# A change to a kernel

A Trainium2 kernel in raw Bass. Each change is traced through the code before it is run; then its result is given, and at the end why.

## The inputs

From the reference program:

~~~python
kernel_name = 'mk_conv_preact_d1_conv_nhwc384_r2_fe2ccc'
_drawn_inputs = setup_inputs
def setup_inputs(seed: int=0):
    np.random.seed(seed)
    _w = jnp.asarray
    def _rec_inputs():
        import jax
        import jax.numpy as jnp
        _gk = jax.random.key(seed)
        x = -0.0001204 + 0.9999 * jax.random.normal(jax.random.fold_in(_gk, 1), (8, 56, 88, 192), jnp.float32)
        return x
    x = _rec_inputs()
    def _L0_conv_setup():
        import jax, jax.numpy as jnp
        import numpy as np
        WH, WW = (7, 11)
        NUM_HEADS = 8
        key = jax.random.key(seed)
        ks = jax.random.split(key, 5)
        B, H, W, C = (8, 56, 88, 192)
        x = jax.random.normal(ks[0], (B, H, W, C), dtype=jnp.float32)
        s = 1.0 / np.sqrt(C)
        qkv_w = jax.random.normal(ks[1], (C, 3 * C), dtype=jnp.float32) * s
        qkv_b = jax.random.normal(ks[2], (3 * C,), dtype=jnp.float32) * 0.02
        proj_w = jax.random.normal(ks[3], (C, C), dtype=jnp.float32) * s
        proj_b = jax.random.normal(ks[4], (C,), dtype=jnp.float32) * 0.02
        return {'x': x, 'qkv_w': qkv_w, 'qkv_b': qkv_b, 'proj_w': proj_w, 'proj_b': proj_b}
    _L0_conv_all = _L0_conv_setup()
    _L0_conv_in = {k: v for k, v in _L0_conv_all.items() if k in ('qkv_w', 'qkv_b', 'proj_w', 'proj_b')}
    del _L0_conv_all
    return {'x': x, 'L0_conv_qkv_w': _L0_conv_in['qkv_w'], 'L0_conv_qkv_b': _L0_conv_in['qkv_b'], 'L0_conv_proj_w': _L0_conv_in['proj_w'], 'L0_conv_proj_b': _L0_conv_in['proj_b']}
def setup_inputs(seed=0):
    import zlib
    import numpy as np
    out = dict(_drawn_inputs(seed))
    spreads = {}
    factors = {'L0_conv_qkv_b': 2.72, 'L0_conv_proj_b': 2.989}
    for name, (base, spread) in spreads.items():
        noise = np.random.default_rng([zlib.crc32(name.encode()), seed]).standard_normal(out[name].shape)
        drawn = base * np.exp(spread * noise) if base else spread * noise
        out[name] = jnp.asarray(drawn.astype(out[name].dtype))
    for name, factor in factors.items():
        out[name] = (out[name] * factor).astype(out[name].dtype)
    return out
~~~

## The kernel

This version passes the check below. Parts that the changes do not touch are left out, as marked.

~~~python
import math
from contextlib import ExitStack
import concourse.bass as bass
from concourse import mybir
F32 = mybir.dt.float32
F16 = mybir.dt.float16
BF16 = mybir.dt.bfloat16
ALU = mybir.AluOpType
ACT = mybir.ActivationFunctionType
AXIS = mybir.AxisListType
RMAX = bass.bass_isa.ReduceOp.max
BATCH, HEIGHT, WIDTH, CH = 8, 56, 88, 192
WIN_H, WIN_W = 7, 11
TOK = WIN_H * WIN_W
TOKE = TOK + 1
HEADS, HD = 8, 24
GROUPS, GCH = 32, 6
EPS = 1e-5
NWC = WIDTH // WIN_W
STRIPS = 2
ROWS = STRIPS * WIN_H
PART = ROWS * NWC
BLOCKS = BATCH * HEIGHT // ROWS
BLOCKS_IMG = HEIGHT // ROWS
WINS = STRIPS * NWC
PAIRS = WINS // 2
N_PAIRS = BLOCKS * PAIRS
PAIRS_IMG = BLOCKS_IMG * PAIRS
TILES = WIN_W
COLS = WINS * TOK
CA, CB = 128, CH - 128
ROW_G, NG, NJ = 32, 4, 2
AUG = HD + 1
FULL = 128
PAD = FULL - TOK
NUM = 4 * TOK
HALF = 2 * WIN_W
N_PART = HALF * GCH // 2
SAMPLES = 4 * PART
DEN_P, DEN_F = 44, 28
STEP_TILES = [(0, 2), (2, 2), (4, 2), (6, 1), (7, 1), (8, 1), (9, 1), (10, 1)]
PIECES = [(0, 4), (4, 3), (7, 2), (9, 2)]
STAT_PIECES = [(0, 6), (6, 5)]
X_LEAD = PAIRS + 2
SPLIT_LEAD = X_LEAD + 1
NORM_LEAD = SPLIT_LEAD + 1
AV_LAG = 1
NUM_LAG = 2
INV_LAG = 4
BACK_LAG = 5
O_LAG = 8
P_LAG = PAIRS + O_LAG
FIRST, END = -NORM_LEAD, N_PAIRS + P_LAG
V_BUFS, NUM_BUFS, DEN_BUFS, INV_BUFS, ROW_BUFS = 4, 8, 4, 4, 8
AUG_ONE = 32768.0
MARGIN = 4.0
BIAS_ROOM = 64.0
LOG_SHIFT = math.log(64.0)
A_HI, B_HI2, A_LO, B_LO1 = range(4)
STAT = 512 - 4 * GROUPS
HI2, LO, ONE = CH, CH + CB, 2 * CH + CB
def exists(index, limit=N_PAIRS):
    return 0 <= index < limit
# ... lines 64 to 79 left out
def window_attention(nc, x, qkv_w, qkv_b, proj_w, proj_b, out):
    x_rows = x.rearrange("b (s r) (w c) d -> (b s) (r w) (c d)", r=ROWS, c=WIN_W)
    x_blk = x.rearrange("b (s r) (w c) d -> (b s) w r (c d)", r=ROWS, c=WIN_W)
    out_blk = out.rearrange("b (s r) (w c) d -> (b s) w r (c d)", r=ROWS, c=WIN_W)
    den_dram = nc.dram_tensor("den_dram", (ROW_BUFS, NG, NUM), F32, kind="Internal").ap()
    with ExitStack() as ctx:
        def sb(name, shape, dt=F32):
            return ctx.enter_context(nc.sbuf_tensor(name, shape, dt))
        def sem(name):
            return ctx.enter_context(nc.semaphore(name))
        ident = sb("ident", [128, 128])
        ident16 = sb("ident16", [128, 128], F16)
        ident_aug = sb("ident_aug", [TOK, TOK], BF16)
        ones = sb("ones", [128, 128])
        wA, wB, wB_lo = sb("wA", [CA, 3 * CH]), sb("wB", [128, 3 * CH]), sb("wB_lo", [128, 3 * CH])
        bias_in, bias_lo = sb("bias_in", [128, 3 * CH]), sb("bias_lo", [128, 3 * CH])
        p32 = sb("p32", [128, NJ, CH])
        W = ("hiA", "loA", "B", "Bb")
        wqk = {k: sb(f"wqk_{k}", [128, 4, NG, ROW_G], F16) for k in W}
        wv = {k: sb(f"wv_{k}", [128, CH], F16) for k in W}
        wp_hi, wp_lo = sb("wp_hi", [128, NJ, CH], F16), sb("wp_lo", [128, NJ, CH], F16)
        bp, bp_hi, bp_lo = sb("bp", [128, CH]), sb("bp_hi", [1, CH], F16), sb("bp_lo", [1, CH], F16)
        big_parts, big_own, big = sb("big_parts", [128, 4, 3]), sb("big_own", [128, 4]), sb("big", [128, 4])
        big_inv, bp_big, scale_inv = sb("big_inv", [128, 4]), sb("bp_big", [128, 1]), sb("scale_inv", [128, 1])
        exp_scale, out_scale, exp_shift = sb("exp_scale", [128, 1]), sb("out_scale", [128, 1]), sb("exp_shift", [128, 1])
        x_stat = [sb(f"x_stat{h}", [PART, HALF, CH]) for h in range(2)]
        stat6 = [sb(f"stat6_{p}", [PART, 2, GROUPS, 6]) for p in range(2)]
        mean_all, rstd_all = sb("mean_all", [PART, BATCH * GROUPS]), sb("rstd_all", [PART, BATCH * GROUPS])
        st_sum, st_var, half_power = sb("st_sum", [PART, GROUPS]), sb("st_var", [PART, GROUPS]), sb("half_power", [PART, GROUPS])
        st_root, newton = sb("st_root", [PART, GROUPS]), sb("newton", [PART, GROUPS])
        st_dev, st_sq = sb("st_dev", [PART, 2, GROUPS, 2]), sb("st_sq", [PART, 2, GROUPS, 2])
        x_norm = [sb(f"x_norm{p}", [PART, TILES, CH]) for p in range(2)]
        x_split = [sb(f"x_split{p}", [PART, TILES, 4 * CA], F16) for p in range(2)]
# ... lines 113 to 129 left out
        ps_s = ctx.enter_context(nc.psum_tensor("ps_s", [128, NG, 512], F32))
        ps_q = ctx.enter_context(nc.psum_tensor("ps_q", [128, 512], F32))
        ps_k = ctx.enter_context(nc.psum_tensor("ps_k", [128, 512], F32))
        ps_a = ctx.enter_context(nc.psum_tensor("ps_a", [128, 512], F32))
        ps_b = ctx.enter_context(nc.psum_tensor("ps_b", [128, 512], F32))
        ps_k16 = ps_k[:, :].bitcast(F16)
        pe_scores, pe_scoresT, pe_max = sem("pe_scores"), sem("pe_scoresT"), sem("pe_max_added")
        pe_q, pe_k, pe_v = sem("pe_q"), sem("pe_k"), sem("pe_v")
        pe_av, pe_proj, pe_xT = sem("pe_av"), sem("pe_proj"), sem("pe_xT")
        act_k, act_exp, act_xT, act_v = sem("act_k"), sem("act_exp"), sem("act_xT"), sem("act_v")
        act_num, act_oT, act_x = sem("act_num"), sem("act_oT"), sem("act_x")
        dve_max, dve_q_hi, dve_q, dve_k = sem("dve_max"), sem("dve_q_hi"), sem("dve_q"), sem("dve_k")
        dve_inv, dve_out = sem("dve_inv"), sem("dve_out")
        pool_o, pool_oT, pool_x = sem("pool_o"), sem("pool_oT"), sem("pool_x")
        dve_centred0, dve_norm0, pool_dup = sem("dve_centred0"), sem("dve_norm0"), sem("pool_dup")
        pool_centred, pool_norm = sem("pool_centred"), sem("pool_norm")
        dma_den = [sem(f"dma_den{p}") for p in range(DEN_BUFS)]
        dma_inv = [sem(f"dma_inv{p}") for p in range(DEN_BUFS)]
# ... lines 148 to 150 left out
        dma_out = [[sem(f"dma_out{p}_{k}") for k in range(len(PIECES))] for p in range(2)]
        dma_stat = [sem(f"dma_stat{p}") for p in range(2)]
        dma_w, dma_rows, dma_bias = sem("dma_w"), sem("dma_rows"), sem("dma_bias")
        pool_const, setup_w, weights_big = sem("pool_const"), sem("setup_w"), sem("weights_big")
        setup_chain, stat_read, stat_dev = sem("setup_chain"), sem("stat_read"), sem("stat_dev")
        pe_mean, pe_var, stat_var, pool_root = sem("pe_mean"), sem("pe_var"), sem("stat_var"), sem("pool_root")
        stats_done = sem("stats_done")
        def reach(eng, semaphore, count):
            if count > 0:
                eng.wait_ge(semaphore, count)
        def parity(s):
            return (s // PAIRS) % 2
        def piece(buf, k):
            t0, n = PIECES[k]
            return buf[:, t0:t0 + n, :].rearrange("p c d -> p (c d)")
        def piece_of(rows, c, k):
            t0, n = PIECES[k]
            return rows[c, :, :, t0 * CH:(t0 + n) * CH]
        def stat_landed(g):
            return 16 * (2 * min(g + 1, 2) + 4 * max(g - 1, 0))
        def x_step(bufs, s):
            t0, n = STEP_TILES[s % PAIRS]
            return bufs[parity(s)][:, t0:t0 + n, :]
        def xT_tokens(buf, c):
            return xT[buf][:, :, 0:COLS].rearrange("p k (v c r) -> p k v c r", v=WINS, c=WIN_W)[:, :, :, c, :]
        def xT_psum(c):
            at = 4 * c * PART
            return ps_k16[:, at:at + 4 * PART].rearrange("p (k v r) -> p k v r", k=4, v=WINS)
        def oT_tokens(t, s):
            at = (s % PAIRS) * 2 * WIN_H
            return t[parity(s)][:, :, :, at:at + 2 * WIN_H].rearrange("p j c t -> p (j c) t")
        def y_bank(r):
            return ps_q if r >= N_PAIRS - PAIRS and r % 2 else ps_b
        def by_column(t):
            return t[:, 0:NUM].rearrange("p (a t) -> p a t", t=2 * WIN_H)
# ... lines 186 to 189 left out
        def of_image(table, g):
            return table[:, g * GROUPS:(g + 1) * GROUPS]
        block = ctx.enter_context(nc.Block())
        @block.sync
        def _(sp):
            sp.wait_ge(pool_const, 3)
            p_rows = proj_w.rearrange("(j g d) c -> g d j c", g=NG, d=HD)
            for g in range(NG):
                sp.dma_start(p32[ROW_G * g:ROW_G * g + HD, :, :], p_rows[g, :, :, :]).then_inc(dma_rows, 16)
            b_row = qkv_b.rearrange("(a c) -> a c", a=1)
            for row in (CB, CB + ROW_G):
                sp.dma_start(bias_in[row:row + 1, :], b_row).then_inc(dma_rows, 16)
            sp.wait_ge(setup_w, 1)
            sp.dma_start(wp_hi[HD:HD + 1, 0, :], bp_hi[:, :]).then_inc(dma_bias, 16)
            sp.dma_start(wp_hi[ROW_G + HD:ROW_G + HD + 1, 0, :], bp_lo[:, :]).then_inc(dma_bias, 16)
            for i in range(FIRST, END):
                p = i - NUM_LAG
                if exists(p):
                    sp.wait_ge(act_num, p + 1)
                    reach(sp, dve_inv, p - DEN_BUFS + 1)
                    sp.dma_start(den[p % DEN_BUFS][:, :], num[p % NUM_BUFS][HD:128:ROW_G, :]).then_inc(dma_den[p % DEN_BUFS], 16)
                d = i - INV_LAG
                if exists(d):
                    sp.wait_ge(dve_inv, d + 1)
                    reach(sp, pool_o, d - ROW_BUFS + 1)
                    sp.dma_start(den_dram[d % ROW_BUFS, :, :].rearrange("g (a e) -> (g a) e", e=DEN_F), inv[d % DEN_BUFS][:, :])\
                        .then_inc(dma_inv[d % DEN_BUFS], 16)
                b = i - BACK_LAG
                if exists(b):
                    sp.wait_ge(dma_inv[b % DEN_BUFS], 16 * (b // DEN_BUFS + 1))
                    reach(sp, pool_o, b - INV_BUFS + 1)
                    for g in range(NG):
                        sp.dma_start(inv_all[b % INV_BUFS][ROW_G * g:ROW_G * (g + 1), :],
                                     den_dram[b % ROW_BUFS, g:g + 1, :].broadcast_to([ROW_G, NUM]))\
                            .then_inc(dma_inv_all[b % INV_BUFS], 16)
                c, r = divmod(i - 5, PAIRS)
                if r % 2 == 0 and 0 <= c < BLOCKS:
                    k = r // 2
                    reach(sp, dma_out[c % 2][k], 16 * (c // 2))
                    sp.dma_start(piece(y_blk[c % 2], k), piece_of(x_blk, c, k)).then_inc(dma_y[c % 2][k], 16)
                for h in range(2):
                    g, r = divmod(i + 67 - 16 * h, PAIRS_IMG)
                    if r % 3 == 0 and r <= 9 and 2 <= g < BATCH:
                        n, k = divmod(r // 3, 2)
                        t0, tiles = STAT_PIECES[k]
                        sp.wait_ge(stat_read, 2 * g + h - 1)
                        sp.dma_start(x_stat[h][:, n * TILES + t0:n * TILES + t0 + tiles, :].rearrange("p c d -> p (c d)"),
                                     x_rows[g * BLOCKS_IMG + 2 * h + n, :, t0 * CH:(t0 + tiles) * CH]).then_inc(dma_stat[h], 16)
            for p in range(2):
                for k in range(len(PIECES)):
                    sp.wait_ge(dma_out[p][k], 16 * (BLOCKS // 2))
        @block.gpsimd
        def _(pool):
# ... lines 243 to 251 left out
                nc.gpsimd.memset(x_split[p][:, :, ONE:], 1.0)
            pool.wait_ge(weights_big, 1)
            nc.gpsimd.partition_all_reduce(big[:, :], big_own[:, :], 128, RMAX).then_inc(weights_big, 1)
            def root(g):
                pool.wait_ge(stat_var, g + 1)
                nc.gpsimd.tensor_tensor(st_root[:, :], st_var[:, :], half_power[:, :], ALU.pow).then_inc(pool_root, 1)
            root(0)
            def of_group(table, g, n):
                return of_image(table, g).unsqueeze(1).unsqueeze(3).broadcast_to([PART, n, GROUPS, GCH])
            for i in range(FIRST, END):
# ... lines 262 to 276 left out
                    pool.wait_ge(pool_centred, n - PAIRS + 1)
                    nc.gpsimd.tensor_tensor(x4, x4, of_group(rstd_all, g, tiles), ALU.mult).then_inc(pool_norm, 1)
                x_s = i + SPLIT_LEAD
                if exists(x_s):
                    pool.wait_ge(act_x, x_s + 1)
                    xs = x_step(x_split, x_s)
                    nc.gpsimd.tensor_copy(xs[:, :, HI2:LO], xs[:, :, CA:CH])
# ... lines 284 to 291 left out
                    root(g)
        @block.scalar
        def _(act):
            nc.scalar.dma_start(wA[:, :], qkv_w[0:CA, :]).then_inc(dma_w, 16)
            nc.scalar.dma_start(wB[0:CB, :], qkv_w[CA:CH, :]).then_inc(dma_w, 16)
            nc.scalar.dma_start(wB[CB:128, :], qkv_w[CA:CH, :]).then_inc(dma_w, 16)
            nc.scalar.dma_start(bp[:, :], proj_b.rearrange("(a c) -> a c", a=1).broadcast_to([128, CH])).then_inc(dma_w, 16)
            def load_half(g, h):
                reach(act, stat_read, 2 * g + h - 1)
                for n in range(2):
                    nc.scalar.dma_start(x_stat[h][:, n * TILES:(n + 1) * TILES, :].rearrange("p c d -> p (c d)"),
                                        x_rows[g * BLOCKS_IMG + 2 * h + n, :, :], max_dma_last_dim=2112)\
                        .then_inc(dma_stat[h], 16)
            def load_x(c, k):
                reach(act, pool_x, PAIRS * (c - 2) + 2 * k + 2)
                nc.scalar.dma_start(piece(x_norm[c % 2], k), piece_of(x_blk, c, k)).then_inc(dma_x[c % 2][k], 16)
            def store_y(c, k):
                act.wait_ge(dve_out, PAIRS * c + 2 * k + 2)
                nc.scalar.dma_start(piece_of(out_blk, c, k), piece(y_blk[c % 2], k)).then_inc(dma_out[c % 2][k], 16)
            for h in range(2):
                load_half(0, h)
            for c in range(2):
                for k in range(len(PIECES)):
                    load_x(c, k)
            load_half(1, 0)
            load_half(1, 1)
            for i in range(FIRST, END):
                p = i - NUM_LAG
                if exists(p):
# ... lines 321 to 324 left out
                if exists(x_s):
                    act.wait_ge(pe_xT, x_s + 1)
                    t0, n = STEP_TILES[x_s % PAIRS]
                    for c in range(n):
                        last = nc.scalar.activation(xT_tokens(parity(x_s), t0 + c), xT_psum(c), ACT.Copy)
                    last.then_inc(act_xT, 1)
                x_s = i + SPLIT_LEAD
                if exists(x_s):
                    if x_s < PAIRS:
                        act.wait_ge(dve_norm0, 1)
                    else:
                        act.wait_ge(pool_norm, x_s - PAIRS + 1)
                    nc.scalar.activation(x_step(x_split, x_s)[:, :, 0:CH], x_step(x_norm, x_s), ACT.Copy)\
# ... lines 338 to 351 left out
                    reach(act, pe_proj, o // PAIRS * PAIRS - PAIRS)
                    nc.scalar.activation(oT_tokens(oT_hi, o), by_column(o32[o % 2]), ACT.Copy).then_inc(act_oT, 1)
                if exists(i):
                    act.wait_ge(pe_scoresT, i + 1)
                    reach(act, pe_av, i - 1)
                    nc.scalar.activation(probs[i % 2][:, :, :].rearrange("p g (a n) -> p g a n", a=4), scores(),
                                         ACT.Exp, bias=exp_shift[0:TOK, :], scale=exp_scale[0:TOK, :])\
# ... lines 359 to 367 left out
        def _(dve):
            chained = [0]
            def link(instruction):
                chained[0] += 1
                instruction.then_inc(setup_chain, 1)
                dve.wait_ge(setup_chain, chained[0])
            tt, ts, copy = nc.vector.tensor_tensor, nc.vector.tensor_scalar, nc.vector.tensor_copy
            memset = nc.vector.memset
            def group_stats(g, h, n):
                if n == 0:
                    dve.wait_ge(dma_stat[h], stat_landed(g))
                last = nc.vector.bn_stats(stat6[g % 2][:, h, n, :], x_stat[h][:, :, GCH * n:GCH * (n + 1)])
                if n == GROUPS - 1:
                    last.then_inc(stat_read, 1)
# ... lines 382 to 403 left out
                link(nc.vector.tensor_reduce(st_sum[:, :], sums, AXIS.XY, ALU.add))
                ts(st_var[:, :], st_sum[:, :], 1.0 / (SAMPLES * N_PART), EPS, ALU.mult, ALU.add).then_inc(stat_var, 1)
            def newton_step(g):
                dve.wait_ge(pool_root, g + 1)
                dve.wait_ge(stat_var, g + 1)
                link(tt(newton[:, :], st_root[:, :], st_root[:, :], ALU.mult))
                link(tt(newton[:, :], newton[:, :], st_var[:, :], ALU.mult))
            def newton_root(g):
                link(ts(newton[:, :], newton[:, :], -0.5, 1.5, ALU.mult, ALU.add))
                tt(of_image(rstd_all, g), st_root[:, :], newton[:, :], ALU.mult).then_inc(stats_done, 1)
# ... lines 414 to 422 left out
            for p in range(2):
                memset(xT[p][:, :, COLS:], 0.0)
            link(memset(big_parts[:, :, :], 0.0))
            def magnitude(kind, n, t):
                return nc.vector.tensor_reduce(big_parts[:, kind, n:n + 1], t, AXIS.X, ALU.max, apply_absolute_value=True)
            dve.wait_ge(dma_w, 4 * 16)
            dve.wait_ge(dma_rows, 6 * 16)
# ... lines 430 to 438 left out
            link(nc.vector.tensor_reduce(big_own[:, :], big_parts[:, :, :], AXIS.X, ALU.max))
            link(ts(big_own[:, :], big_own[:, :], 1e-30, None, ALU.max))
            ts(big_own[:, 0:2], big_own[:, 0:2], MARGIN, None, ALU.mult).then_inc(weights_big, 1)
            for h in range(2):
                for n in range(GROUPS):
                    group_stats(0, h, n)
            mean(0)
            deviations(0)
            square(0)
            second_moments(0)
            variance(0)
            newton_step(0)
            newton_root(0)
            for k in range(len(PIECES)):
                dve.wait_ge(dma_x[0][k], 16)
            dve.wait_ge(stats_done, 1)
            x4 = x_norm[0][:, :, :].rearrange("p c (g k) -> p c g k", k=GCH)
            def of_group(table):
                return of_image(table, 0).unsqueeze(1).unsqueeze(3).broadcast_to([PART, TILES, GROUPS, GCH])
            tt(x4, x4, of_group(mean_all), ALU.subtract).then_inc(dve_centred0, 1)
            dve.wait_ge(dve_centred0, 1)
            tt(x4, x4, of_group(rstd_all), ALU.mult).then_inc(dve_norm0, 1)
            dve.wait_ge(weights_big, 2)
            link(nc.vector.reciprocal(scale_inv[:, :], big[:, 2:3]))
            link(ts(bp_big[:, :], bp_big[:, :], 1.0 / BIAS_ROOM, None, ALU.mult))
            link(tt(bp_big[:, :], bp_big[:, :], scale_inv[:, :], ALU.mult))
            link(tt(big[:, 3:4], big[:, 3:4], bp_big[:, :], ALU.max))
            link(tt(out_scale[:, :], big[:, 2:3], big[:, 3:4], ALU.mult))
            link(nc.vector.reciprocal(scale_inv[:, :], out_scale[:, :]))
            link(ts(bp[:, :], bp[:, :], scale_inv[:, :], None, ALU.mult))
            link(copy(bp_hi[:, :], bp[0:1, :]))
            link(tt(bp_lo[:, :], bp[0:1, :], bp_hi[:, :], ALU.subtract))
            link(nc.vector.reciprocal(big_inv[:, :], big[:, :]))
            link(tt(exp_scale[:, :], big[:, 0:1], big[:, 1:2], ALU.mult))
            link(ts(exp_scale[:, :], exp_scale[:, :], float(HD) ** -0.5, None, ALU.mult))
            for kind in range(3):
                cols = slice(kind * CH, (kind + 1) * CH)
                for w in (wA, wB, bias_in):
                    last = ts(w[:, cols], w[:, cols], big_inv[:, kind:kind + 1], None, ALU.mult)
            link(ts(p32[:, :, :], p32[:, :, :], big_inv[:, 3:4], None, ALU.mult))
            def spread(t, rows=slice(0, 128)):
                return t[rows, :, :, :].rearrange("p a g e -> p (a g) e")[:, :, 0:HD]
            def by_head(w, rows=slice(0, 128)):
                return w[rows, 0:2 * CH].rearrange("p (h d) -> p h d", d=HD)
            top, low, r64, r96 = slice(0, CB), slice(CB, 128), slice(CB, CB + ROW_G), slice(CB + ROW_G, 128)
            v = slice(2 * CH, 3 * CH)
            copy(spread(wqk["hiA"]), by_head(wA))
            copy(wv["hiA"][:, :], wA[:, v])
            copy(spread(wqk["Bb"]), by_head(wB))
            copy(wv["Bb"][:, :], wB[:, v])
            copy(wp_hi[:, :, :], p32[:, :, :])
            copy(spread(wqk["B"], top), by_head(wB, top))
            link(copy(wv["B"][top, :], wB[top, v]))
            tt(spread(wqk["loA"]), by_head(wA), spread(wqk["hiA"]), ALU.subtract)
            tt(wv["loA"][:, :], wA[:, v], wv["hiA"][:, :], ALU.subtract)
            tt(wp_lo[:, :, :], p32[:, :, :], wp_hi[:, :, :], ALU.subtract).then_inc(setup_w, 1)
            tt(spread(wqk["B"], low), by_head(wB, low), spread(wqk["Bb"], low), ALU.subtract)
            link(tt(wv["B"][low, :], wB[low, v], wv["Bb"][low, :], ALU.subtract))
            copy(spread(wqk["Bb"], low), by_head(bias_in, low))
            link(copy(wv["Bb"][low, :], bias_in[low, v]))
            tt(bias_lo[r96, 0:2 * CH].rearrange("p (h d) -> p h d", d=HD), by_head(bias_in, r96), spread(wqk["Bb"], r96), ALU.subtract)
            link(tt(bias_lo[r96, v], bias_in[r96, v], wv["Bb"][r96, :], ALU.subtract))
            copy(spread(wqk["Bb"], r96), by_head(bias_lo, r96))
            copy(wv["Bb"][r96, :], bias_lo[r96, v])
            link(memset(wqk["Bb"][CB:CB + 1, 2:4, :, HD:HD + 1], AUG_ONE))
            dve.wait_ge(pool_const, 6)
            copy(ident16[:, :], ident[:, :])
            ts(ident_aug[:, :], ident[0:TOK, 0:TOK], 1.0 / AUG_ONE, None, ALU.mult).then_inc(setup_w, 1)
            for i in range(FIRST, END):
                if exists(i):
                    dve.wait_ge(pe_scores, i + 1)
# ... lines 510 to 553 left out
        def _(pe):
# ... lines 555 to 563 left out
            pe.wait_ge(pool_const, 6)
            means(0, True)
            squares(0, True)
            pe.wait_ge(setup_w, 2)
            pe.wait_ge(dma_bias, 2 * 16)
            reach(pe, stat_var, 1)
            def products(dst, pairs, first=True):
                for n, (lhsT, rhs) in enumerate(pairs):
                    last = mm(dst, lhsT, rhs, start=first and n == 0, stop=n == len(pairs) - 1, skip_group_check=True)
                return last
            PASSES = ((A_HI, "hiA"), (A_HI, "loA"), (A_LO, "hiA"), (B_HI2, "B"), (B_LO1, "Bb"))
            def qk_projection(bank, which, j, s):
                at = 2 * (s % PAIRS) * TOK
                dst = bank[:, 2 * j * TOKE:2 * (j + 1) * TOKE].rearrange("p (w n) -> p w n", w=2)[:, :, 0:TOK]
                return products(dst, [(wqk[w][:, 2 * which + j, :, :].rearrange("p g e -> p (g e)"),
                                       xT[parity(s)][:, c, at:at + 2 * TOK]) for c, w in PASSES], first=j == 0)
# ... lines 580 to 614 left out
            for i in range(FIRST, END):
# ... lines 616 to 625 left out
                                          skip_group_check=True)
                    last.then_inc(pe_scores, 1)
                r = i - P_LAG
                if exists(r):
                    reach(pe, dve_out, r if r <= N_PAIRS - PAIRS else r - 1)
                    if r == N_PAIRS - PAIRS + 1:
                        pe.wait_ge(dve_q, N_PAIRS)
# ... lines 633 to 635 left out
                        last = project(y_bank(r), r, c)
                    last.then_inc(pe_proj, 1)
                v = i + 1
                if exists(v):
                    reach(pe, act_xT, min(v // PAIRS * PAIRS + PAIRS, N_PAIRS))
                    reach(pe, act_num, i - NUM_LAG + 1)
                    reach(pe, act_v, v)
                    v_projection(v).then_inc(pe_v, 1)
                k = i + 1
                if exists(k):
                    pe.wait_ge(act_xT, min(i + X_LEAD, N_PAIRS))
                    reach(pe, dve_k, k)
                    qk_projection(ps_k, 1, 0, k)
                    qk_projection(ps_k, 1, 1, k).then_inc(pe_k, 1)
                if exists(i):
                    pe.wait_ge(dve_max, i + 1)
                    for w in range(2):
                        for j in range(NJ):
                            at = (2 * j + w) * TOKE
                            last = mm(ps_q[:, at:at + TOK], neg_max[:, 2 * w + j, :, :].rearrange("p g e -> p (g e)"),
                                      ident_aug[:, :], start=False, stop=True, skip_group_check=True)
                    last.then_inc(pe_max, 1)
                    pe.wait_ge(dve_k, i + 1)
                    transposed_scores(i, ((k_hi[i % 2], q_hi), (k_lo[i % 2], q_hi)), True)
                if exists(i):
                    pe.wait_ge(dve_q, i + 1)
# ... lines 662 to 671 left out
                x_s = i + X_LEAD
                if exists(x_s):
                    reach(pe, dve_k, i + 2)
                    reach(pe, act_xT, x_s)
                    pe.wait_ge(pool_x, x_s + 1)
                    t0, n = STEP_TILES[x_s % PAIRS]
                    for c in range(n):
                        for chunk in range(4):
                            at = (4 * c + chunk) * PART
                            last = nc.tensor.transpose(ps_k16[:, at:at + PART],
                                                       x_split[parity(x_s)][:, t0 + c, chunk * CA:(chunk + 1) * CA],
                                                       ident16[0:PART, 0:PART])
                    last.then_inc(pe_xT, 1)
# ... lines 685 to 691 left out
def kernel(x, L0_conv_qkv_w, L0_conv_qkv_b, L0_conv_proj_w, L0_conv_proj_b):
# ... lines 693 to 698 left out
    args = [nc.dram_tensor(name, a.shape, mybir.dt.from_np(a.dtype), kind="ExternalInput").ap()
            for name, a in arrays.items()]
    out = nc.dram_tensor("out", (BATCH, HEIGHT, WIDTH, CH), F32, kind="ExternalOutput").ap()
# ... lines 702 to 705 left out
~~~

## The check

Each version is built for the chip and then run in the instruction-level simulator with its race detector on. The run must end, and the outputs must be finite and agree with the reference within bounds. A version can fail by a data race, a semaphore race, a deadlock, NaN or inf, wrong values, a read of memory that it has not written, or a refusal by the build. The simulator fills memory that was never written with NaN and refuses most reads of bytes that still belong to an earlier tile.

## Change 1, to the kernel above

~~~diff
--- before.py
+++ after.py
@@ -92,7 +92,7 @@
         ident_aug = sb("ident_aug", [TOK, TOK], BF16)
         ones = sb("ones", [128, 128])
         wA, wB, wB_lo = sb("wA", [CA, 3 * CH]), sb("wB", [128, 3 * CH]), sb("wB_lo", [128, 3 * CH])
-        bias_in, bias_lo = sb("bias_in", [128, 3 * CH]), sb("bias_lo", [128, 3 * CH])
+        bias_in = sb("bias_in", [128, 3 * CH])
         p32 = sb("p32", [128, NJ, CH])
         W = ("hiA", "loA", "B", "Bb")
         wqk = {k: sb(f"wqk_{k}", [128, 4, NG, ROW_G], F16) for k in W}
@@ -106,7 +106,7 @@
         stat6 = [sb(f"stat6_{p}", [PART, 2, GROUPS, 6]) for p in range(2)]
         mean_all, rstd_all = sb("mean_all", [PART, BATCH * GROUPS]), sb("rstd_all", [PART, BATCH * GROUPS])
         st_sum, st_var, half_power = sb("st_sum", [PART, GROUPS]), sb("st_var", [PART, GROUPS]), sb("half_power", [PART, GROUPS])
-        st_root, newton = sb("st_root", [PART, GROUPS]), sb("newton", [PART, GROUPS])
+        st_root, st_log, newton = sb("st_root", [PART, GROUPS]), sb("st_log", [PART, GROUPS]), sb("newton", [PART, GROUPS])
         st_dev, st_sq = sb("st_dev", [PART, 2, GROUPS, 2]), sb("st_sq", [PART, 2, GROUPS, 2])
         x_norm = [sb(f"x_norm{p}", [PART, TILES, CH]) for p in range(2)]
         x_split = [sb(f"x_split{p}", [PART, TILES, 4 * CA], F16) for p in range(2)]
@@ -132,7 +132,7 @@
         ps_k = ctx.enter_context(nc.psum_tensor("ps_k", [128, 512], F32))
         ps_a = ctx.enter_context(nc.psum_tensor("ps_a", [128, 512], F32))
         ps_b = ctx.enter_context(nc.psum_tensor("ps_b", [128, 512], F32))
-        ps_k16 = ps_k[:, :].bitcast(F16)
+        ps_k16, ps_b16 = ps_k[:, :].bitcast(F16), ps_b[:, :].bitcast(F16)
         pe_scores, pe_scoresT, pe_max = sem("pe_scores"), sem("pe_scoresT"), sem("pe_max_added")
         pe_q, pe_k, pe_v = sem("pe_q"), sem("pe_k"), sem("pe_v")
         pe_av, pe_proj, pe_xT = sem("pe_av"), sem("pe_proj"), sem("pe_xT")
@@ -141,7 +141,9 @@
         dve_max, dve_q_hi, dve_q, dve_k = sem("dve_max"), sem("dve_q_hi"), sem("dve_q"), sem("dve_k")
         dve_inv, dve_out = sem("dve_inv"), sem("dve_out")
         pool_o, pool_oT, pool_x = sem("pool_o"), sem("pool_oT"), sem("pool_x")
-        dve_centred0, dve_norm0, pool_dup = sem("dve_centred0"), sem("dve_norm0"), sem("pool_dup")
+        dve_centred0, dve_norm0, dve_x0 = sem("dve_centred0"), sem("dve_norm0"), sem("dve_x0")
+        dve_scales, dve_bp, act_scaled, act_w, act_wp = sem("dve_scales"), sem("dve_bp"), sem("act_scaled"), sem("act_w"), sem("act_wp")
+        act_log, act_root, pool_w, pool_wp, dve_const = sem("act_log"), sem("act_root"), sem("pool_w"), sem("pool_wp"), sem("dve_const")
         pool_centred, pool_norm = sem("pool_centred"), sem("pool_norm")
         dma_den = [sem(f"dma_den{p}") for p in range(DEN_BUFS)]
         dma_inv = [sem(f"dma_inv{p}") for p in range(DEN_BUFS)]
@@ -151,7 +153,7 @@
         dma_out = [[sem(f"dma_out{p}_{k}") for k in range(len(PIECES))] for p in range(2)]
         dma_stat = [sem(f"dma_stat{p}") for p in range(2)]
         dma_w, dma_rows, dma_bias = sem("dma_w"), sem("dma_rows"), sem("dma_bias")
-        pool_const, setup_w, weights_big = sem("pool_const"), sem("setup_w"), sem("weights_big")
+        pool_const, weights_big = sem("pool_const"), sem("weights_big")
         setup_chain, stat_read, stat_dev = sem("setup_chain"), sem("stat_read"), sem("stat_dev")
         pe_mean, pe_var, stat_var, pool_root = sem("pe_mean"), sem("pe_var"), sem("stat_var"), sem("pool_root")
         stats_done = sem("stats_done")
@@ -173,9 +175,11 @@
             return bufs[parity(s)][:, t0:t0 + n, :]
         def xT_tokens(buf, c):
             return xT[buf][:, :, 0:COLS].rearrange("p k (v c r) -> p k v c r", v=WINS, c=WIN_W)[:, :, :, c, :]
-        def xT_psum(c):
+        def x_bank(s):
+            return ps_b16 if s < PAIRS and s % 2 else ps_k16
+        def xT_psum(bank, c):
             at = 4 * c * PART
-            return ps_k16[:, at:at + 4 * PART].rearrange("p (k v r) -> p k v r", k=4, v=WINS)
+            return bank[:, at:at + 4 * PART].rearrange("p (k v r) -> p k v r", k=4, v=WINS)
         def oT_tokens(t, s):
             at = (s % PAIRS) * 2 * WIN_H
             return t[parity(s)][:, :, :, at:at + 2 * WIN_H].rearrange("p j c t -> p (j c) t")
@@ -192,14 +196,24 @@
         block = ctx.enter_context(nc.Block())
         @block.sync
         def _(sp):
-            sp.wait_ge(pool_const, 3)
+            sp.dma_start(wA[:, :], qkv_w[0:CA, :]).then_inc(dma_w, 16)
+            sp.dma_start(wB[0:CB, :], qkv_w[CA:CH, :]).then_inc(dma_w, 16)
+            sp.dma_start(wB[CB:128, :], qkv_w[CA:CH, :]).then_inc(dma_w, 16)
+            sp.dma_start(bp[:, :], proj_b.rearrange("(a c) -> a c", a=1).broadcast_to([128, CH])).then_inc(dma_w, 16)
+            sp.wait_ge(pool_const, 2)
             p_rows = proj_w.rearrange("(j g d) c -> g d j c", g=NG, d=HD)
             for g in range(NG):
                 sp.dma_start(p32[ROW_G * g:ROW_G * g + HD, :, :], p_rows[g, :, :, :]).then_inc(dma_rows, 16)
             b_row = qkv_b.rearrange("(a c) -> a c", a=1)
             for row in (CB, CB + ROW_G):
                 sp.dma_start(bias_in[row:row + 1, :], b_row).then_inc(dma_rows, 16)
-            sp.wait_ge(setup_w, 1)
+            for h in range(2):
+                sp.wait_ge(stat_read, h + 1)
+                for n in range(2):
+                    sp.dma_start(x_stat[h][:, n * TILES:(n + 1) * TILES, :].rearrange("p c d -> p (c d)"),
+                                 x_rows[BLOCKS_IMG + 2 * h + n, :, :]).then_inc(dma_stat[h], 16)
+            sp.wait_ge(dve_bp, 1)
+            sp.wait_ge(pool_wp, 1)
             sp.dma_start(wp_hi[HD:HD + 1, 0, :], bp_hi[:, :]).then_inc(dma_bias, 16)
             sp.dma_start(wp_hi[ROW_G + HD:ROW_G + HD + 1, 0, :], bp_lo[:, :]).then_inc(dma_bias, 16)
             for i in range(FIRST, END):
@@ -252,10 +266,28 @@
                 nc.gpsimd.memset(x_split[p][:, :, ONE:], 1.0)
             pool.wait_ge(weights_big, 1)
             nc.gpsimd.partition_all_reduce(big[:, :], big_own[:, :], 128, RMAX).then_inc(weights_big, 1)
+            def spread(t, rows=slice(0, 128)):
+                return t[rows, :, :, :].rearrange("p a g e -> p (a g) e")[:, :, 0:HD]
+            def by_head(w, rows=slice(0, 128)):
+                return w[rows, 0:2 * CH].rearrange("p (h d) -> p h d", d=HD)
+            def minus(out, a, b):
+                return nc.gpsimd.tensor_tensor(out, a, b, ALU.subtract)
+            low, r96, v = slice(CB, 128), slice(CB + ROW_G, 128), slice(2 * CH, 3 * CH)
+            pool.wait_ge(act_w, 1)
+            minus(spread(wqk["loA"]), by_head(wA), spread(wqk["hiA"]))
+            minus(wv["loA"][:, :], wA[:, v], wv["hiA"][:, :]).then_inc(pool_w, 1)
+            pool.wait_ge(pool_w, 1)
+            minus(spread(wqk["B"], low), by_head(wB, low), spread(wqk["B"], low))
+            minus(wv["B"][low, :], wB[low, v], wv["B"][low, :]).then_inc(pool_w, 1)
+            pool.wait_ge(pool_w, 2)
+            minus(spread(wqk["Bb"], r96), by_head(bias_in, r96), spread(wqk["Bb"], r96))
+            minus(wv["Bb"][r96, :], bias_in[r96, v], wv["Bb"][r96, :]).then_inc(pool_w, 1)
+            pool.wait_ge(pool_w, 3)
+            nc.gpsimd.memset(wqk["Bb"][CB:CB + 1, 2:4, :, HD:HD + 1], AUG_ONE).then_inc(pool_w, 1)
+            pool.wait_ge(pool_w, 4)
             def root(g):
                 pool.wait_ge(stat_var, g + 1)
                 nc.gpsimd.tensor_tensor(st_root[:, :], st_var[:, :], half_power[:, :], ALU.pow).then_inc(pool_root, 1)
-            root(0)
             def of_group(table, g, n):
                 return of_image(table, g).unsqueeze(1).unsqueeze(3).broadcast_to([PART, n, GROUPS, GCH])
             for i in range(FIRST, END):
@@ -277,7 +309,10 @@
                     pool.wait_ge(pool_centred, n - PAIRS + 1)
                     nc.gpsimd.tensor_tensor(x4, x4, of_group(rstd_all, g, tiles), ALU.mult).then_inc(pool_norm, 1)
                 x_s = i + SPLIT_LEAD
-                if exists(x_s):
+                if x_s == PAIRS:
+                    pool.wait_ge(act_wp, 1)
+                    minus(wp_lo[:, :, :], p32[:, :, :], wp_hi[:, :, :]).then_inc(pool_wp, 1)
+                if exists(x_s) and x_s >= PAIRS:
                     pool.wait_ge(act_x, x_s + 1)
                     xs = x_step(x_split, x_s)
                     nc.gpsimd.tensor_copy(xs[:, :, HI2:LO], xs[:, :, CA:CH])
@@ -292,29 +327,49 @@
                     root(g)
         @block.scalar
         def _(act):
-            nc.scalar.dma_start(wA[:, :], qkv_w[0:CA, :]).then_inc(dma_w, 16)
-            nc.scalar.dma_start(wB[0:CB, :], qkv_w[CA:CH, :]).then_inc(dma_w, 16)
-            nc.scalar.dma_start(wB[CB:128, :], qkv_w[CA:CH, :]).then_inc(dma_w, 16)
-            nc.scalar.dma_start(bp[:, :], proj_b.rearrange("(a c) -> a c", a=1).broadcast_to([128, CH])).then_inc(dma_w, 16)
-            def load_half(g, h):
-                reach(act, stat_read, 2 * g + h - 1)
-                for n in range(2):
-                    nc.scalar.dma_start(x_stat[h][:, n * TILES:(n + 1) * TILES, :].rearrange("p c d -> p (c d)"),
-                                        x_rows[g * BLOCKS_IMG + 2 * h + n, :, :], max_dma_last_dim=2112)\
-                        .then_inc(dma_stat[h], 16)
             def load_x(c, k):
-                reach(act, pool_x, PAIRS * (c - 2) + 2 * k + 2)
+                if c == 2:
+                    act.wait_ge(dve_x0, 2 * k + 2)
+                reach(act, pool_x, PAIRS * (c - 3) + 2 * k + 2)
                 nc.scalar.dma_start(piece(x_norm[c % 2], k), piece_of(x_blk, c, k)).then_inc(dma_x[c % 2][k], 16)
             def store_y(c, k):
                 act.wait_ge(dve_out, PAIRS * c + 2 * k + 2)
                 nc.scalar.dma_start(piece_of(out_blk, c, k), piece(y_blk[c % 2], k)).then_inc(dma_out[c % 2][k], 16)
             for h in range(2):
-                load_half(0, h)
+                for n in range(2):
+                    nc.scalar.dma_start(x_stat[h][:, n * TILES:(n + 1) * TILES, :].rearrange("p c d -> p (c d)"),
+                                        x_rows[2 * h + n, :, :]).then_inc(dma_stat[h], 16)
             for c in range(2):
                 for k in range(len(PIECES)):
                     load_x(c, k)
-            load_half(1, 0)
-            load_half(1, 1)
+            def spread(t, rows=slice(0, 128)):
+                return t[rows, :, :, :].rearrange("p a g e -> p (a g) e")[:, :, 0:HD]
+            def by_head(w, rows=slice(0, 128)):
+                return w[rows, 0:2 * CH].rearrange("p (h d) -> p h d", d=HD)
+            top, low, v = slice(0, CB), slice(CB, 128), slice(2 * CH, 3 * CH)
+            act.wait_ge(dve_scales, 1)
+            for kind in range(3):
+                cols = slice(kind * CH, (kind + 1) * CH)
+                for w in (wA, wB, bias_in):
+                    last = nc.scalar.activation(w[:, cols], w[:, cols], ACT.Copy, scale=big_inv[:, kind:kind + 1])
+            last.then_inc(act_scaled, 1)
+            act.wait_ge(act_scaled, 1)
+            nc.scalar.activation(spread(wqk["hiA"]), by_head(wA), ACT.Copy)
+            nc.scalar.activation(wv["hiA"][:, :], wA[:, v], ACT.Copy)
+            nc.scalar.activation(spread(wqk["B"]), by_head(wB), ACT.Copy)
+            nc.scalar.activation(wv["B"][:, :], wB[:, v], ACT.Copy)
+            nc.scalar.activation(spread(wqk["Bb"], top), by_head(wB, top), ACT.Copy)
+            nc.scalar.activation(wv["Bb"][top, :], wB[top, v], ACT.Copy)
+            nc.scalar.activation(spread(wqk["Bb"], low), by_head(bias_in, low), ACT.Copy)
+            nc.scalar.activation(wv["Bb"][low, :], bias_in[low, v], ACT.Copy).then_inc(act_w, 1)
+            act.wait_ge(stat_var, 1)
+            nc.scalar.activation(st_log[:, :], st_var[:, :], ACT.Ln).then_inc(act_log, 1)
+            act.wait_ge(act_log, 1)
+            nc.scalar.activation(st_root[:, :], st_log[:, :], ACT.Exp, scale=-0.5).then_inc(act_root, 1)
+            act.wait_ge(dve_scales, 2)
+            nc.scalar.activation(p32[:, :, :], p32[:, :, :], ACT.Copy, scale=big_inv[:, 3:4]).then_inc(act_scaled, 1)
+            act.wait_ge(act_scaled, 2)
+            nc.scalar.activation(wp_hi[:, :, :], p32[:, :, :], ACT.Copy).then_inc(act_wp, 1)
             for i in range(FIRST, END):
                 p = i - NUM_LAG
                 if exists(p):
@@ -326,12 +381,12 @@
                     act.wait_ge(pe_xT, x_s + 1)
                     t0, n = STEP_TILES[x_s % PAIRS]
                     for c in range(n):
-                        last = nc.scalar.activation(xT_tokens(parity(x_s), t0 + c), xT_psum(c), ACT.Copy)
+                        last = nc.scalar.activation(xT_tokens(parity(x_s), t0 + c), xT_psum(x_bank(x_s), c), ACT.Copy)
                     last.then_inc(act_xT, 1)
                 x_s = i + SPLIT_LEAD
                 if exists(x_s):
                     if x_s < PAIRS:
-                        act.wait_ge(dve_norm0, 1)
+                        act.wait_ge(dve_norm0, (1, 1, 2, 2, 3, 3, 3, 3)[x_s])
                     else:
                         act.wait_ge(pool_norm, x_s - PAIRS + 1)
                     nc.scalar.activation(x_step(x_split, x_s)[:, :, 0:CH], x_step(x_norm, x_s), ACT.Copy)\
@@ -352,6 +407,8 @@
                     reach(act, pe_proj, o // PAIRS * PAIRS - PAIRS)
                     nc.scalar.activation(oT_tokens(oT_hi, o), by_column(o32[o % 2]), ACT.Copy).then_inc(act_oT, 1)
                 if exists(i):
+                    if i == 0:
+                        act.wait_ge(dve_scales, 3)
                     act.wait_ge(pe_scoresT, i + 1)
                     reach(act, pe_av, i - 1)
                     nc.scalar.activation(probs[i % 2][:, :, :].rearrange("p g (a n) -> p g a n", a=4), scores(),
@@ -404,7 +461,10 @@
                 link(nc.vector.tensor_reduce(st_sum[:, :], sums, AXIS.XY, ALU.add))
                 ts(st_var[:, :], st_sum[:, :], 1.0 / (SAMPLES * N_PART), EPS, ALU.mult, ALU.add).then_inc(stat_var, 1)
             def newton_step(g):
-                dve.wait_ge(pool_root, g + 1)
+                if g == 0:
+                    dve.wait_ge(act_root, 1)
+                else:
+                    dve.wait_ge(pool_root, g)
                 dve.wait_ge(stat_var, g + 1)
                 link(tt(newton[:, :], st_root[:, :], st_root[:, :], ALU.mult))
                 link(tt(newton[:, :], newton[:, :], st_var[:, :], ALU.mult))
@@ -423,6 +483,9 @@
             for p in range(2):
                 memset(xT[p][:, :, COLS:], 0.0)
             link(memset(big_parts[:, :, :], 0.0))
+            dve.wait_ge(pool_const, 6)
+            copy(ident16[:, :], ident[:, :])
+            ts(ident_aug[:, :], ident[0:TOK, 0:TOK], 1.0 / AUG_ONE, None, ALU.mult).then_inc(dve_const, 1)
             def magnitude(kind, n, t):
                 return nc.vector.tensor_reduce(big_parts[:, kind, n:n + 1], t, AXIS.X, ALU.max, apply_absolute_value=True)
             dve.wait_ge(dma_w, 4 * 16)
@@ -439,71 +502,55 @@
             link(nc.vector.tensor_reduce(big_own[:, :], big_parts[:, :, :], AXIS.X, ALU.max))
             link(ts(big_own[:, :], big_own[:, :], 1e-30, None, ALU.max))
             ts(big_own[:, 0:2], big_own[:, 0:2], MARGIN, None, ALU.mult).then_inc(weights_big, 1)
-            for h in range(2):
-                for n in range(GROUPS):
-                    group_stats(0, h, n)
+            for n in range(GROUPS):
+                group_stats(0, 0, n)
+            dve.wait_ge(weights_big, 2)
+            nc.vector.reciprocal(big_inv[:, 0:3], big[:, 0:3]).then_inc(dve_scales, 1)
+            for n in range(GROUPS):
+                group_stats(0, 1, n)
             mean(0)
             deviations(0)
             square(0)
             second_moments(0)
             variance(0)
-            newton_step(0)
-            newton_root(0)
-            for k in range(len(PIECES)):
-                dve.wait_ge(dma_x[0][k], 16)
-            dve.wait_ge(stats_done, 1)
-            x4 = x_norm[0][:, :, :].rearrange("p c (g k) -> p c g k", k=GCH)
-            def of_group(table):
-                return of_image(table, 0).unsqueeze(1).unsqueeze(3).broadcast_to([PART, TILES, GROUPS, GCH])
-            tt(x4, x4, of_group(mean_all), ALU.subtract).then_inc(dve_centred0, 1)
-            dve.wait_ge(dve_centred0, 1)
-            tt(x4, x4, of_group(rstd_all), ALU.mult).then_inc(dve_norm0, 1)
-            dve.wait_ge(weights_big, 2)
             link(nc.vector.reciprocal(scale_inv[:, :], big[:, 2:3]))
             link(ts(bp_big[:, :], bp_big[:, :], 1.0 / BIAS_ROOM, None, ALU.mult))
             link(tt(bp_big[:, :], bp_big[:, :], scale_inv[:, :], ALU.mult))
             link(tt(big[:, 3:4], big[:, 3:4], bp_big[:, :], ALU.max))
+            nc.vector.reciprocal(big_inv[:, 3:4], big[:, 3:4]).then_inc(dve_scales, 1)
+            newton_step(0)
+            newton_root(0)
+            dve.wait_ge(stats_done, 1)
+            def of_group(table, n):
+                return of_image(table, 0).unsqueeze(1).unsqueeze(3).broadcast_to([PART, n, GROUPS, GCH])
+            def normalise(part, t0, n):
+                x4 = x_norm[0][:, t0:t0 + n, :].rearrange("p c (g k) -> p c g k", k=GCH)
+                tt(x4, x4, of_group(mean_all, n), ALU.subtract).then_inc(dve_centred0, 1)
+                dve.wait_ge(dve_centred0, part)
+                tt(x4, x4, of_group(rstd_all, n), ALU.mult).then_inc(dve_norm0, 1)
+            def split_rest(step):
+                dve.wait_ge(act_x, step + 1)
+                xs = x_step(x_split, step)
+                copy(xs[:, :, HI2:LO], xs[:, :, CA:CH])
+                tt(xs[:, :, LO:ONE], x_step(x_norm, step), xs[:, :, 0:CH], ALU.subtract).then_inc(dve_x0, 1)
+            dve.wait_ge(dma_x[0][0], 16)
+            normalise(1, 0, 4)
+            dve.wait_ge(dma_x[0][1], 16)
+            normalise(2, 4, 3)
+            split_rest(0)
+            split_rest(1)
+            dve.wait_ge(dma_x[0][2], 16)
+            dve.wait_ge(dma_x[0][3], 16)
+            normalise(3, 7, 4)
+            for step in range(2, PAIRS):
+                split_rest(step)
             link(tt(out_scale[:, :], big[:, 2:3], big[:, 3:4], ALU.mult))
             link(nc.vector.reciprocal(scale_inv[:, :], out_scale[:, :]))
             link(ts(bp[:, :], bp[:, :], scale_inv[:, :], None, ALU.mult))
             link(copy(bp_hi[:, :], bp[0:1, :]))
-            link(tt(bp_lo[:, :], bp[0:1, :], bp_hi[:, :], ALU.subtract))
-            link(nc.vector.reciprocal(big_inv[:, :], big[:, :]))
+            tt(bp_lo[:, :], bp[0:1, :], bp_hi[:, :], ALU.subtract).then_inc(dve_bp, 1)
             link(tt(exp_scale[:, :], big[:, 0:1], big[:, 1:2], ALU.mult))
-            link(ts(exp_scale[:, :], exp_scale[:, :], float(HD) ** -0.5, None, ALU.mult))
-            for kind in range(3):
-                cols = slice(kind * CH, (kind + 1) * CH)
-                for w in (wA, wB, bias_in):
-                    last = ts(w[:, cols], w[:, cols], big_inv[:, kind:kind + 1], None, ALU.mult)
-            link(ts(p32[:, :, :], p32[:, :, :], big_inv[:, 3:4], None, ALU.mult))
-            def spread(t, rows=slice(0, 128)):
-                return t[rows, :, :, :].rearrange("p a g e -> p (a g) e")[:, :, 0:HD]
-            def by_head(w, rows=slice(0, 128)):
-                return w[rows, 0:2 * CH].rearrange("p (h d) -> p h d", d=HD)
-            top, low, r64, r96 = slice(0, CB), slice(CB, 128), slice(CB, CB + ROW_G), slice(CB + ROW_G, 128)
-            v = slice(2 * CH, 3 * CH)
-            copy(spread(wqk["hiA"]), by_head(wA))
-            copy(wv["hiA"][:, :], wA[:, v])
-            copy(spread(wqk["Bb"]), by_head(wB))
-            copy(wv["Bb"][:, :], wB[:, v])
-            copy(wp_hi[:, :, :], p32[:, :, :])
-            copy(spread(wqk["B"], top), by_head(wB, top))
-            link(copy(wv["B"][top, :], wB[top, v]))
-            tt(spread(wqk["loA"]), by_head(wA), spread(wqk["hiA"]), ALU.subtract)
-            tt(wv["loA"][:, :], wA[:, v], wv["hiA"][:, :], ALU.subtract)
-            tt(wp_lo[:, :, :], p32[:, :, :], wp_hi[:, :, :], ALU.subtract).then_inc(setup_w, 1)
-            tt(spread(wqk["B"], low), by_head(wB, low), spread(wqk["Bb"], low), ALU.subtract)
-            link(tt(wv["B"][low, :], wB[low, v], wv["Bb"][low, :], ALU.subtract))
-            copy(spread(wqk["Bb"], low), by_head(bias_in, low))
-            link(copy(wv["Bb"][low, :], bias_in[low, v]))
-            tt(bias_lo[r96, 0:2 * CH].rearrange("p (h d) -> p h d", d=HD), by_head(bias_in, r96), spread(wqk["Bb"], r96), ALU.subtract)
-            link(tt(bias_lo[r96, v], bias_in[r96, v], wv["Bb"][r96, :], ALU.subtract))
-            copy(spread(wqk["Bb"], r96), by_head(bias_lo, r96))
-            copy(wv["Bb"][r96, :], bias_lo[r96, v])
-            link(memset(wqk["Bb"][CB:CB + 1, 2:4, :, HD:HD + 1], AUG_ONE))
-            dve.wait_ge(pool_const, 6)
-            copy(ident16[:, :], ident[:, :])
-            ts(ident_aug[:, :], ident[0:TOK, 0:TOK], 1.0 / AUG_ONE, None, ALU.mult).then_inc(setup_w, 1)
+            ts(exp_scale[:, :], exp_scale[:, :], float(HD) ** -0.5, None, ALU.mult).then_inc(dve_scales, 1)
             for i in range(FIRST, END):
                 if exists(i):
                     dve.wait_ge(pe_scores, i + 1)
@@ -564,9 +611,8 @@
             pe.wait_ge(pool_const, 6)
             means(0, True)
             squares(0, True)
-            pe.wait_ge(setup_w, 2)
-            pe.wait_ge(dma_bias, 2 * 16)
-            reach(pe, stat_var, 1)
+            pe.wait_ge(dve_const, 1)
+            pe.wait_ge(stat_var, 1)
             def products(dst, pairs, first=True):
                 for n, (lhsT, rhs) in enumerate(pairs):
                     last = mm(dst, lhsT, rhs, start=first and n == 0, stop=n == len(pairs) - 1, skip_group_check=True)
@@ -626,6 +672,9 @@
                                           skip_group_check=True)
                     last.then_inc(pe_scores, 1)
                 r = i - P_LAG
+                if r == 0:
+                    pe.wait_ge(pool_wp, 1)
+                    pe.wait_ge(dma_bias, 2 * 16)
                 if exists(r):
                     reach(pe, dve_out, r if r <= N_PAIRS - PAIRS else r - 1)
                     if r == N_PAIRS - PAIRS + 1:
@@ -636,6 +685,8 @@
                         last = project(y_bank(r), r, c)
                     last.then_inc(pe_proj, 1)
                 v = i + 1
+                if v == 0:
+                    pe.wait_ge(pool_w, 4)
                 if exists(v):
                     reach(pe, act_xT, min(v // PAIRS * PAIRS + PAIRS, N_PAIRS))
                     reach(pe, act_num, i - NUM_LAG + 1)
@@ -646,7 +697,6 @@
                     pe.wait_ge(act_xT, min(i + X_LEAD, N_PAIRS))
                     reach(pe, dve_k, k)
                     qk_projection(ps_k, 1, 0, k)
-                    qk_projection(ps_k, 1, 1, k).then_inc(pe_k, 1)
                 if exists(i):
                     pe.wait_ge(dve_max, i + 1)
                     for w in range(2):
@@ -655,6 +705,9 @@
                             last = mm(ps_q[:, at:at + TOK], neg_max[:, 2 * w + j, :, :].rearrange("p g e -> p (g e)"),
                                       ident_aug[:, :], start=False, stop=True, skip_group_check=True)
                     last.then_inc(pe_max, 1)
+                if exists(k):
+                    qk_projection(ps_k, 1, 1, k).then_inc(pe_k, 1)
+                if exists(i):
                     pe.wait_ge(dve_k, i + 1)
                     transposed_scores(i, ((k_hi[i % 2], q_hi), (k_lo[i % 2], q_hi)), True)
                 if exists(i):
@@ -672,13 +725,17 @@
                 x_s = i + X_LEAD
                 if exists(x_s):
                     reach(pe, dve_k, i + 2)
-                    reach(pe, act_xT, x_s)
-                    pe.wait_ge(pool_x, x_s + 1)
+                    if x_s < PAIRS:
+                        reach(pe, act_xT, x_s - 1)
+                        pe.wait_ge(dve_x0, x_s + 1)
+                    else:
+                        pe.wait_ge(act_xT, x_s)
+                        pe.wait_ge(pool_x, x_s - PAIRS + 1)
                     t0, n = STEP_TILES[x_s % PAIRS]
                     for c in range(n):
                         for chunk in range(4):
                             at = (4 * c + chunk) * PART
-                            last = nc.tensor.transpose(ps_k16[:, at:at + PART],
+                            last = nc.tensor.transpose(x_bank(x_s)[:, at:at + PART],
                                                        x_split[parity(x_s)][:, t0 + c, chunk * CA:(chunk + 1) * CA],
                                                        ident16[0:PART, 0:PART])
                     last.then_inc(pe_xT, 1)
~~~

### Trace

1. Hunks in order.
   - `bias_lo` goes; `st_log`, `ps_b16` and new semaphores arrive; `pool_dup` and `setup_w` go.
   - `x_bank` sends odd steps below 8 to `ps_b`.
   - SP takes the `dma_w` loads, waits `pool_const` 2 (was 3), loads image 1 into `x_stat`, and waits `dve_bp` and `pool_wp`.
   - Pool takes the low-part subtractions (`pool_w`, `pool_wp`), drops `root(0)`, and splits x only from step 8.
   - ACT takes the scaling, the high parts and a Ln/Exp seed; `load_x` counts change.
   - DVE moves identities forward, computes reciprocals early, normalises in three parts and splits steps 0..7 (`dve_x0`).
   - PE has new waits, and half of the k projection moves past the max matmuls.

2. Constants: PAIRS=8, BLOCKS=32, N_PAIRS=256, X_LEAD=10, SPLIT_LEAD=11, NORM_LEAD=12, PART=112. The loop begins at i=-12.

3. `sp.wait_ge(pool_const, 2)` guards DMAs into `p32` and `bias_in`. Are both memsets among the first two increments? The Pool lines that make the increments are left out, so this rests unproved either way. No printed line contradicts it. PE and DVE still wait for 6.

4. Do the statistic loads count correctly? ACT gives `dma_stat[h]` 2x16=32, and `stat_landed(0)`=32. SP issues image 1's half h only after `stat_read` h+1, incremented by the last `group_stats(0, h, ...)`, so 32 cannot be met by a later load. `stat_landed(1)`=64 matches. The x_stat overwrite is ordered by the same wait.

5. Weight scaling: ACT waits `dve_scales` 1, incremented by the reciprocal of `big[:, 0:3]` after `weights_big` 2. DVE's magnitude reads of wA, wB and bias_in precede that on its FIFO, so the in-place scaling follows them. `act_scaled` separates scaling from the copies. `big_inv[:, 3:4]` is written after the linked max and signalled as `dve_scales` 2, before the p32 scaling. Each per-partition scale has the shape [128,1], which the Trainium skill gives as an ACTIVATE operand.

6. Are the weight values unchanged?
   - `B` is rounded wB in all rows by ACT, then rows 64..127 become wB minus that rounding, in place on Pool; rows 0..63 stay high.
   - `Bb` holds rounded wB in 0..63 and rounded bias in 64..127, then rows 96..127 become the bias remainder.
   - The memset writes row 64, column 24, outside `[:, :, 0:HD]`.
   This equals the old result. Pool waits `act_w` and touches no PSUM here. PE waits `pool_w` 4 at v=0 (i=-1), ahead of the v and k projections; q projection lines are left out.

7. Output weights: `act_wp`, then `wp_lo` on Pool at x_s=8 (i=-3), then `pool_wp`, after which SP writes the bias rows into `wp_hi`. Thus Pool has read wp_hi before the DMA. PE waits `pool_wp` and `dma_bias` at r=0, i=16. Could SP's block before its loop starve Pool before i=-3? Pool's printed work there needs dma_x (ACT queue), stats of image 0 and act_wp, none from SP's loop.

8. Statistics seed: ACT waits `stat_var` 1, Ln with `act_log`, then Exp(-0.5 log v) with `act_root`. `newton_step(0)` waits `act_root`; g>=1 waits `pool_root` g, matching a Pool sequence without root(0). Newton refines the seed. Root(1) overwrites st_root only after stat_var 2, later on DVE than newton_root(0).

9. Normalising: parts are tiles 0..3, 4..6, 7..10. Steps 0,1 cover tiles 0..3, steps 2,3 tiles 4..6, steps 4..7 tiles 7..10, which matches `(1, 1, 2, 2, 3, 3, 3, 3)`. DMA waits match PIECES. `dve_centred0` counts 1,2,3 with `part`.

10. Splitting: `split_rest(step)` waits `act_x` step+1, which followed `dve_norm0`. It writes columns 192:256 and 256:448. Columns 448:512 come from Pool's memset; who orders it for PE now? The memset precedes `partition_all_reduce`, whose increment gives `weights_big` 2; DVE waited for that before any dve_x0. An all-core completion of the later instruction implies each core finished its earlier share, so PE reads initialised bytes.

11. Can DVE's pre-loop splitting deadlock? act_x 1 (ACT i=-11) needs norm part 1. At i=-9 ACT waits pe_xT 1, at i=-10 PE waits dve_x0 1, DVE reaches split_rest(0) after part 2, which waits only on DMAs. Step 1: act_x 2, dve_x0 2, pe_xT 2. Last: act_x 8 at i=-4 follows pe_xT 6, needing dve_x0 6 and act_xT 4. No edge to DVE's main loop appears: image-1 work has SP load image 2 at i=-3 on `stat_read` 3, so its means belong later, though those lines are partly left out.

12. PSUM banks: step 0 ps_k, step 1 ps_b, step 2 ps_k with `reach(act_xT, x_s - 1)`=1, so step 0 was read. Step 7 on ps_b waits act_xT 6. Step 8 on ps_k waits act_xT 8. Step 1 covers 8x112=896 halves, 448 words, of ps_b; is a statistic still live in ps_q? `pe.wait_ge(stat_var, 1)` precedes the loop, so image 0's sums are read. PE and ACT therefore hold different banks at once, as the collision rule of the Trainium skill demands. The v projection at i=-1 waits act_xT 8, so ps_b is free.

13. `pool_x` now counts from step 8: PE waits x_s-7; `load_x(3, k)` waits 2k+2, `load_x(2, k)` waits dve_x0 2k+2, and its pool_x count is at most 0 and skipped. Piece k equals steps 2k and 2k+1. This agrees.

14. The k projection's second half now follows `dve_max` i+1. Does DVE need pe_k i+2 before dve_max i+1? Its loop begins with `pe_scores` i+1, and pe_scores is issued earlier in the PE iteration; the rest is left out. start=j==0 still precedes j=1 on ps_k, and the max matmuls go to ps_q.

15. exp_scale reaches ACT through `dve_scales` 3 at i=0; bp_lo through `dve_bp`. ident16 and ident_aug reach PE through `dve_const`.

16. Nothing printed fails. The riskiest new access is PE and ACT alternating ps_b and ps_k, closed by `reach(pe, act_xT, x_s - 1)`; the residue is the unseen order behind `pool_const` 2 and the moved k projection. The forecast is a pass.

Verdict before the run: it passes the check (chance of passing: 77 in 100).

### Result

The version passed the check.

## Why change 1 passed

A near version failed with a data race:

~~~text
RaceCondition: Serialization hazard (Pool instruction with Q7 core 4 reading SBUF partitions 64-79 then Pool instruction with Q7 core 0 reading SBUF partitions 64-79): the earlier instruction is Pool instruction #18 and engine Pool is only synchronized with Pool instructions through #15 when the current instruction issues; two Q7 cores both reading, or both writing, the same 16 SBUF partitions at the same time can corrupt data and hang the Pool engine (seen on trn2 hardware). Make the Pool engine wait for the earlier instruction's completion before it issues the current one.
Earlier instruction:
[cut]
~~~

From that version to this one:

~~~diff
--- before.py
+++ after.py
@@ -214,5 +214,5 @@
                                  x_rows[BLOCKS_IMG + 2 * h + n, :, :]).then_inc(dma_stat[h], 16)
             sp.wait_ge(dve_bp, 1)
-            sp.wait_ge(act_wp, 1)
+            sp.wait_ge(pool_wp, 1)
             sp.dma_start(wp_hi[HD:HD + 1, 0, :], bp_hi[:, :]).then_inc(dma_bias, 16)
             sp.dma_start(wp_hi[ROW_G + HD:ROW_G + HD + 1, 0, :], bp_lo[:, :]).then_inc(dma_bias, 16)
@@ -276,10 +276,14 @@
             pool.wait_ge(act_w, 1)
             minus(spread(wqk["loA"]), by_head(wA), spread(wqk["hiA"]))
-            minus(wv["loA"][:, :], wA[:, v], wv["hiA"][:, :])
+            minus(wv["loA"][:, :], wA[:, v], wv["hiA"][:, :]).then_inc(pool_w, 1)
+            pool.wait_ge(pool_w, 1)
             minus(spread(wqk["B"], low), by_head(wB, low), spread(wqk["B"], low))
-            minus(wv["B"][low, :], wB[low, v], wv["B"][low, :])
+            minus(wv["B"][low, :], wB[low, v], wv["B"][low, :]).then_inc(pool_w, 1)
+            pool.wait_ge(pool_w, 2)
             minus(spread(wqk["Bb"], r96), by_head(bias_in, r96), spread(wqk["Bb"], r96))
-            minus(wv["Bb"][r96, :], bias_in[r96, v], wv["Bb"][r96, :])
+            minus(wv["Bb"][r96, :], bias_in[r96, v], wv["Bb"][r96, :]).then_inc(pool_w, 1)
+            pool.wait_ge(pool_w, 3)
             nc.gpsimd.memset(wqk["Bb"][CB:CB + 1, 2:4, :, HD:HD + 1], AUG_ONE).then_inc(pool_w, 1)
+            pool.wait_ge(pool_w, 4)
             def root(g):
                 pool.wait_ge(stat_var, g + 1)
@@ -683,5 +687,5 @@
                 v = i + 1
                 if v == 0:
-                    pe.wait_ge(pool_w, 1)
+                    pe.wait_ge(pool_w, 4)
                 if exists(v):
                     reach(pe, act_xT, min(v // PAIRS * PAIRS + PAIRS, N_PAIRS))
~~~

The place that could most easily have broken is Pool's new run of subtractions. Their operands start at different partitions: the `loA` pair covers all 128 from partition 0, the `low` pair starts at 64 (`slice(CB, 128)`), the `r96` pair at 96, and the memset at row `CB`, 64. Q7 cores are counted from an operand's start partition, so partitions 64-79 belong to core 4 in a full-height instruction and to core 0 in a `low` one.

The near version had no wait between these groups. Its message names a Pool instruction with core 4 reading partitions 64-79, then one with core 0 reading the same, synchronized only through #15 while the earlier is #18. The likely pair is `minus(wv["loA"][:, :], wA[:, v], wv["hiA"][:, :])` and the first `low` subtraction; the message prints ids, not lines.

Here each group's last subtraction increments `pool_w`, and `pool.wait_ge(pool_w, 1)`, 2 and 3 precede each change of start partition; `pool.wait_ge(pool_w, 4)` follows the memset. The rule, that two cores must not both read or both write the same 16 partitions at once, comes from the message. The GPSIMD page adds that consecutive Pool instructions are no barrier between cores. PE's wait rose from 1 to 4 because the memset's increment is now the fourth; it still waits for the end of the run before the v and k projections. The hunk that turns `sp.wait_ge(act_wp, 1)` into `sp.wait_ge(pool_wp, 1)` is a separate repair, which the message does not concern: it keeps SP's DMA into `wp_hi` behind Pool's read of `wp_hi` for `wp_lo`.

The trace in hindsight. The forecast was right, but the trace missed the place that mattered. Step 6 checked the values of Pool's subtractions and that PE waits `pool_w` 4; it did not ask which core serves partitions 64-79 in neighbouring instructions, nor what Pool's own waits on 1, 2 and 3 are for.

Step 10 stands. By the GPSIMD page an instruction completes only when all eight cores have signalled, and a core takes up the next instruction only after its share of the one before, so the completion of `partition_all_reduce` covers the earlier memset of `x_split`. What completion does not do is hold back the next Pool instruction, and that is the gap which the waits on `pool_w` close.

Steps 3, 11 and 14 rested on left-out lines: the `pool_const` order, the later means and the DVE loop. The pass settles these for the simulator; the chip is not run.

To carry over. When work moves to Pool, compare the start partitions of each instruction with those of the earlier Pool instructions that Pool is not yet synchronized with; where they differ and both read, or both write, the same 16 partitions, look for a Pool wait that covers the earlier one's completion, or an explicit drain, between them.
